# A change to a kernel

A Trainium2 kernel in raw Bass. Each change is traced through the code before it is run; then its result is given, and at the end why.

## The inputs

From the reference program:

~~~python
kernel_name = 'mk_perceiver_d1_seqx_r2_a2e981'
~~~

The reference program's inputs, by name, type and shape:

~~~text
x: float32 [2, 128, 2048]
ctx_4096: float32 [2, 2048, 2048]
L0_xattn_x1_scale: float32 [1]
L0_xattn_x1_zp: float32 [1]
L0_xattn_x2_scale: float32 [1]
L0_xattn_x2_zp: float32 [1]
L0_attn_attn_qkvw: float32 [2048, 6144]
L0_attn_attn_qkvb: float32 [6144]
L0_attn_attn_ow: float32 [2048, 2048]
L0_attn_attn_ob: float32 [2048]
L0_ffn_W_base: float32 [2048, 2048]
L0_ffn_b_base: float32 [2048]
L0_ffn_W_router: float32 [8, 2048]
L0_ffn_A: float32 [8, 16, 2048]
L0_ffn_B: float32 [8, 2048, 16]
~~~

## The kernel

This version passes the check below. Parts that the changes do not touch are left out, as marked.

~~~python
import concourse.bass as bass
from concourse import mybir
from contextlib import ExitStack
B, T, D = 2, 128, 2048
P = 128
HEADS, HD = 32, 64
EXPERTS, RANK = 8, 16
LORA_SCALING = 32.0 / RANK
EPS = 1e-5
KT = D // P
COLS = 512
CH = D // COLS
PIECES = 4
KP = KT // PIECES
PIECE = KP * COLS
GROUPS = HEADS * HD // COLS
TILES = COLS // P
AW = EXPERTS * RANK + EXPERTS
SCALE = HD ** -0.5
ROUND = 1.5 * 2.0 ** 23
QMAX = 255.0
BASE16 = 1024.0
CTX_PIECES = B * CH * PIECES
CTX_SLOTS = 2 * PIECES
HALF_FROM = CTX_PIECES - 2
OW0 = 3 * GROUPS
BASE0 = OW0 + CH
LORA = BASE0 + 1
def perceiver_layer(nc, x_in, ctx_pieces, quant_in, qkv_pieces, qk_bias_in, v_bias_in, ow_pieces, ob_in,
                    base_pieces, base_bias_in, aw_pieces, expert_b_in, out):
    fp32, f32r, fp16, u32 = mybir.dt.float32, mybir.dt.float32r, mybir.dt.float16, mybir.dt.uint32
    u8 = mybir.dt.uint8
    ALU = mybir.AluOpType
    ACT = mybir.ActivationFunctionType
    AX = mybir.AxisListType
    ctx = ExitStack()
    with ctx:
        def sb(name, shape, dt=fp32):
            return ctx.enter_context(nc.sbuf_tensor(name, shape, dt))
        def sem(name):
            return ctx.enter_context(nc.semaphore(name))
        x = sb("x", [P, B, D])
        xT = sb("xT", [P, KT, 2, B * T], f32r)
        xT_hi, xT_lo = xT[:, :, 0, :], xT[:, :, 1, :]
        attT_hi = sb("attT_hi", [P, KT, B * T], f32r)
        attT_lo = sb("attT_lo", [P, KT, B * T], f32r)
        raw = sb("raw", [P, PIECES, PIECE])
        hwT_hi, hwT_lo = (attT_lo[:, i, :] for i in range(2))
        expert_b_hi, expert_b_lo = (attT_hi[:, i * KT // 2:(i + 1) * KT // 2, :].rearrange("p k t -> p (k t)")
                                    for i in range(2))
        with nc.sbuf_tensor("ctx_raw", [P, CTX_SLOTS, PIECE], fp32) as ctx_raw:
            pass
        w_hi = sb("w_hi", [P, PIECES, PIECE], f32r)
        w_lo = sb("w_lo", [P, PIECES, PIECE], f32r)
        group = sb("group", [P, 3, 1024])
        qT = group[:, 0, :].rearrange("p (t n) -> p t n", t=TILES)
        kT = group[:, 1, :].rearrange("p (t n) -> p t n", t=TILES)
        v = group[:, 2, :].rearrange("p (b n) -> p b n", b=B)
        xn = group[:, 0:2, :].rearrange("p a n -> p (a n)")
        xq = group[:, 2, :].bitcast(fp16)
        xq_bytes = group[:, 0, 0:D // 4].bitcast(u8)
        soft = sb("soft", [P, 4, COLS])
        probs = soft[:, 0:2, :]
        probsT = soft[:, 2:4, :]
        xqT = soft[:, :, :].rearrange("p a n -> p (a n)").bitcast(fp16).rearrange(
            "p (b k t) -> p b k t", b=B, k=KT)
        h_part = soft[:, 0, :]
        h = soft[:, 1, :]
        rows = sb("rows", [P, 2, D])
        ctx_q = rows[:, :, :].rearrange("p a n -> p (a n)").bitcast(fp16).rearrange(
            "p (s n) -> p s n", s=PIECES)
        ctx_bytes = rows[:, :, :].rearrange("p a n -> p (a n)").bitcast(u8).rearrange(
            "p (s n two) -> p s n two", s=PIECES, two=2)
        expert_b = rows[:, 1, :]
        ident = sb("ident", [P, P])
        ident_h = sb("ident_h", [P, P], fp16)
        ones_h = sb("ones_h", [P, P], fp16)
        qk_bias = sb("qk_bias", [P, 2 * KT])
        quant = sb("quant", [P, 4])
        quant_col = sb("quant_col", [4, 1])
        quant_rows = sb("quant_rows", [4, P])
        inv_s1, inv_s2, centre, off1, off2, s12, col_scale, off12 = (sb(n, [P, 1]) for n in (
            "inv_s1", "inv_s2", "centre", "off1", "off2", "s12", "col_scale", "off12"))
        row_term = sb("row_term", [P, B])
        row_sum = sb("row_sum", [P, B])
        stats = sb("stats", [P, B, CH, 6])
        mean_var = sb("mean_var", [P, B, 2])
        var_eps, root, inv_root, better, rstd, xq_scale, xq_bias = (sb(n, [P, B]) for n in (
            "var_eps", "root", "inv_root", "better", "rstd", "xq_scale", "xq_bias"))
        row_max, neg_max, exp_sum, inv_sum = (sb(n, [P, 4, TILES]) for n in (
            "row_max", "neg_max", "exp_sum", "inv_sum"))
        expert_ids = sb("expert_ids", [P, EXPERTS])
        top_prob, route_exp, route_prob, one_hot, combine = (sb(n, [P, B, EXPERTS]) for n in (
            "top_prob", "route_exp", "route_prob", "one_hot", "combine"))
        top_id = sb("top_id", [P, B, EXPERTS], u32)
        top_idf = sb("top_idf", [P, B, EXPERTS])
        route_max, route_sum, route_inv, top2_sum, top2_inv = (sb(n, [P, B]) for n in (
            "route_max", "route_sum", "route_inv", "top2_sum", "top2_inv"))
        top2_weight = sb("top2_weight", [P, B, 2])
        ps = ctx.enter_context(nc.psum_tensor("ps", [P, 8, COLS], fp32))
        SET_A, SET_B = 0, 2
        SCORES, PROBST, ATT = 4, 6, 7
        x_in_done = [sem(f"x_in_done{b}") for b in range(B)]
        quant_in_done = sem("quant_in_done")
        quant_ones = sem("quant_ones")
        quant_spread = sem("quant_spread")
        quant_turned = sem("quant_turned")
        ident_ready = sem("ident_ready")
        qk_bias_done = sem("qk_bias_done")
        ctx_in = [sem(f"ctx_in{s}") for s in range(CTX_SLOTS)]
        ctx_half_in = [[sem(f"ctx_half_in{i}{h}") for h in range(2)] for i in range(2)]
        v0_in = [[sem(f"v0_in{j}{h}") for h in range(2)] for j in range(PIECES)]
        weights_in = [sem(f"weights_in{j}") for j in range(PIECES)]
        row_in = [sem(f"row_in{i}") for i in range(2)]
        constants = sem("constants")
        ident_zero = sem("ident_zero")
        setup = sem("setup")
        quant_ready = sem("quant_ready")
        root_arg, root_done = sem("root_arg"), sem("root_done")
        xq_affine = sem("xq_affine")
        xq_scaled = sem("xq_scaled")
        xq_ready = sem("xq_ready")
        xq_summed = sem("xq_summed")
        xq_turned = sem("xq_turned")
        xqT_ready = sem("xqT_ready")
        ctx_even = sem("ctx_even")
        ctx_odd = sem("ctx_odd")
        ctx_clear = sem("ctx_clear")
        ctx_used = sem("ctx_used")
        row_added = sem("row_added")
        x0_stats = sem("x0_stats")
        ctx_summed = sem("ctx_summed")
        sums_added = sem("sums_added")
        x1_ready = sem("x1_ready")
        x1_stats = sem("x1_stats")
        normalised = sem("normalised")
        xn_turned = sem("xn_turned")
        xT_hi_ready = sem("xT_hi_ready")
        xT_ready = sem("xT_ready")
        v0_half_ready = sem("v0_half_ready")
        w_hi_ready = sem("w_hi_ready")
        w_ready = sem("w_ready")
        w_used = sem("w_used")
        m0_done = sem("m0_done")
        qk_part = sem("qk_part")
        qk_stored = sem("qk_stored")
        k0_tile_done, k0_tile_part, k0_tile_stored = sem("k0_tile_done"), sem("k0_tile_part"), sem("k0_tile_stored")
        v_stored = sem("v_stored")
        scored = sem("scored")
        max_ready, neg_max_ready = sem("max_ready"), sem("neg_max_ready")
        exp_ready = sem("exp_ready")
        inv_sum_ready = sem("inv_sum_ready")
        probs_ready = sem("probs_ready")
        probs_turned = sem("probs_turned")
        probsT_ready = sem("probsT_ready")
        att_done = sem("att_done")
        att_hi_ready = sem("att_hi_ready")
        att_ready = sem("att_ready")
        bias_added = sem("bias_added")
        x2_ready = sem("x2_ready")
        x2_stats = sem("x2_stats")
        h_part_ready = sem("h_part_ready")
        h_ready = sem("h_ready")
        route_exps = sem("route_exps")
        route_arg = sem("route_arg")
        hw_ready = sem("hw_ready")
        hw_turned = sem("hw_turned")
        hwT_ready = sem("hwT_ready")
        expert_b_hi_ready = sem("expert_b_hi_ready")
        expert_b_ready = sem("expert_b_ready")
        out_summed = sem("out_summed")
        out_ready = sem("out_ready")
        stored = sem("stored")
        block = ctx.enter_context(nc.Block())
        def ctx_slot(c, j):
            return c % 2 * PIECES + j
        def ctx_bank(n):
            return SET_A if n % 2 else SET_B
        def half_of(half, width=PIECE):
            return slice(half * width // 2, (half + 1) * width // 2)
        def columns(n):
            return bass.ds(n * COLS, COLS)
        @block.sync
        def _(sp):
            sp.dma_start(x[:, 0, :], x_in[0, :, :]).then_inc(x_in_done[0], 16)
            def ctx_piece(c, slot):
                sp.dma_start(ctx_raw[:, slot, :], ctx_pieces[c, slot % PIECES, :, :]).then_inc(ctx_in[slot], 16)
            for slot in range(PIECES):
                ctx_piece(0, slot)
            sp.dma_start(x[:, 1, :], x_in[1, :, :]).then_inc(x_in_done[1], 16)
            for slot in range(PIECES, CTX_SLOTS):
                ctx_piece(1, slot)
            def slot_free(pair, slot):
                sp.wait_ge(ctx_odd if slot % 2 else ctx_even, (pair - 1) * PIECES + slot // 2 + 1)
            last_pair = B * CH // 2 - 1
            with sp.Fori(1, last_pair) as pair:
                for slot in range(CTX_SLOTS):
                    slot_free(pair, slot)
                    ctx_piece(2 * pair + slot // PIECES, slot)
            for slot in range(CTX_SLOTS):
                slot_free(last_pair, slot)
                if slot < CTX_SLOTS - 2:
                    ctx_piece(2 * last_pair + slot // PIECES, slot)
                else:
                    for half in range(2):
                        sp.dma_start(ctx_raw[:, slot, half_of(half)],
                                     ctx_pieces[B * CH - 1, slot % PIECES, :, half_of(half)])\
                          .then_inc(ctx_half_in[slot - CTX_SLOTS + 2][half], 16)
            def straight_piece(source, c, j):
                width = source.shape[-1] // 2
                for h in range(2):
                    part = slice(h * width, (h + 1) * width)
                    sp.dma_start(raw[:, j, part], source[c, j, :, part]).then_inc(weights_in[j], 16)
            def weight_piece(source, c, w, j):
                sp.wait_ge(w_ready, (w - 1) * PIECES + j + 1)
                straight_piece(source, c, j)
            for j in range(PIECES):
                for half in range(2):
                    sp.dma_start(raw[:, j, half_of(half)], qkv_pieces[0, j, :, half_of(half)]).then_inc(v0_in[j][half], 16)
            def halves_piece(c, w, i):
                pair, half = i // 2, i % 2
                sp.wait_ge(w_ready, (w - 1) * PIECES + i + 1)
                for h in range(2):
                    source = qkv_pieces[c, 2 * half + h, :, :].rearrange("p (k n) -> p k n", k=KP)
                    sp.dma_start(raw[:, i, h * PIECE // 2:(h + 1) * PIECE // 2].rearrange("p (k n) -> p k n", k=KP),
                                 source[:, :, pair * COLS // 2:(pair + 1) * COLS // 2]).then_inc(weights_in[i], 16)
            for i in range(PIECES):
                halves_piece(1, 1, i)
            sp.dma_start(qk_bias[:, :], qk_bias_in).then_inc(qk_bias_done, 16)
            for i in range(PIECES):
                halves_piece(2, 2, i)
            with sp.Fori(1, GROUPS) as g:
                for c in range(2):
                    for i in range(PIECES):
                        halves_piece(3 * g + c, 3 * g + c, i)
                for j in range(PIECES):
                    weight_piece(qkv_pieces, 3 * g + 2, 3 * g + 2, j)
            with sp.Fori(0, CH) as c:
                for j in range(PIECES):
                    weight_piece(ow_pieces, c, c + OW0, j)
            for j in range(PIECES):
                weight_piece(base_pieces, 0, BASE0, j)
            for j in range(PIECES):
                weight_piece(aw_pieces, 0, LORA, j)
            with sp.Fori(1, CH) as c:
                for j in range(PIECES):
                    weight_piece(base_pieces, c, c + LORA, j)
            for c in range(CH):
                for b in range(B):
                    sp.wait_ge(out_ready, 2 * c + b + 1)
                    sp.dma_start(out[b, :, c * COLS:(c + 1) * COLS], x[:, b, c * COLS:(c + 1) * COLS])\
                      .then_inc(stored, 16)
            sp.wait_ge(stored, 16 * CH * B)
        @block.gpsimd
        def _(pool):
            def make_ident(m, done):
                pool.affine_select(out=m[:, :], in_=m[:, :], compare_op=ALU.not_equal, fill=1.0, base=0,
                                   pattern=[[-1, P]], channel_multiplier=1).then_inc(done, 1)
            pool.memset(ident[:, :], 0.0).then_inc(ident_zero, 1)
            pool.memset(ident_h[:, :], 0.0).then_inc(ident_zero, 1)
            pool.wait_ge(ident_zero, 2)
            make_ident(ident, ident_ready)
            pool.memset(rows[:, :, :].rearrange("p a n -> p (a n)").bitcast(fp16), BASE16).then_inc(ctx_clear, 1)
            make_ident(ident_h, constants)
            pool.memset(ones_h[:, :], 1.0).then_inc(constants, 1)
            for e in range(EXPERTS):
                ins = pool.memset(expert_ids[:, e:e + 1], float(e))
            ins.then_inc(constants, 1)
            pool.wait_ge(ctx_used, CTX_PIECES)
            pool.wait_ge(w_hi_ready, PIECES)
            pool.dma_start(rows[:, 0, :], v_bias_in.partition_broadcast(P)).then_inc(row_in[0], 16)
            pool.wait_ge(w_used, PIECES)
            pool.dma_start(rows[:, 1, :], ob_in.partition_broadcast(P)).then_inc(row_in[1], 16)
            pool.wait_ge(row_in[1], 16)
            pool.wait_ge(normalised, B)
            pool.wait_ge(w_used, PIECES * (1 + 1))
            for b in range(B):
                pool.tensor_tensor(x[:, b, :], x[:, b, :], rows[:, 1, :], ALU.add).then_inc(bias_added, 1)
            pool.wait_ge(bias_added, B)
            pool.dma_start(expert_b, expert_b_in).then_inc(row_in[1], 16)
            pool.wait_ge(v_stored, B * GROUPS)
            pool.dma_start(rows[:, 0, :], base_bias_in.partition_broadcast(P)).then_inc(row_in[0], 16)
            pool.wait_ge(row_in[0], 32)
            pool.wait_ge(normalised, 2 * B)
            pool.wait_ge(hw_ready, B)
            for n in range(CH):
                for b in range(B):
                    xc = x[:, b, columns(n)]
                    pool.tensor_tensor(xc, xc, rows[:, 0, columns(n)], ALU.add).then_inc(bias_added, 1)
        @block.scalar
        def _(act):
            def ln_root(k, b):
                act.wait_ge(root_arg, k)
                act.activation(root[:, b:b + 1], var_eps[:, b:b + 1], ACT.Sqrt).then_inc(root_done, 1)
            def xq_scale_shift(b):
                act.wait_ge(xq_affine, b + 1)
                if b:
                    act.wait_ge(xq_ready, b)
                    act.wait_ge(xq_summed, b)
                act.activation(xq_bytes, x[:, b, :], ACT.Identity, scale=xq_scale[:, b:b + 1],
                               bias=xq_bias[:, b:b + 1]).then_inc(xq_scaled, 1)
            def xq_sums(b):
                act.wait_ge(xq_ready, b + 1)
                act.activation(xn, xq, ACT.Copy, accum_out=row_sum[:, b:b + 1]).then_inc(xq_summed, 1)
            def xq_copies(b):
                for i in range(2):
                    act.wait_ge(xq_turned, 2 * b + i + 1)
                    act.activation(xqT[:, b, 8 * i:8 * i + 8, :].rearrange("p k t -> p (k t)"),
                                   ps[:, 4 + 2 * b + i, :].bitcast(fp16), ACT.Copy).then_inc(xqT_ready, 1)
            def ctx_quantise(p):
                c, j = p // PIECES, p % PIECES
                act.wait_ge(ctx_in[ctx_slot(c, j)], 16 * (c // 2 + 1))
                if c:
                    act.wait_ge(ctx_used, p - PIECES + 1)
                else:
                    act.wait_ge(ctx_clear, 1)
                act.activation(ctx_bytes[:, j, :, 0], ctx_raw[:, ctx_slot(c, j), :], ACT.Identity,
                               scale=inv_s2[:, 0:1], bias=quant[:, 3:4]).then_inc(ctx_even, 1)
            def add_row_term(b):
                act.wait_ge(quant_ready, b + 2)
                act.activation(x[:, b, :], x[:, b, :], ACT.Identity, bias=row_term[:, b:b + 1]).then_inc(row_added, 1)
            def xT_round(k, b, tiles=range(4)):
                for i in tiles:
                    act.wait_ge(xn_turned, k + i + 1)
                    act.activation(xT_hi[:, 4 * i:4 * i + 4, b * T:(b + 1) * T],
                                   ps[:, 4 + i, :].rearrange("p (k t) -> p k t", k=4), ACT.Copy)\
                       .then_inc(xT_hi_ready, 1)
            act.dma_start(quant_col[:, :], quant_in.rearrange("(p o) -> p o", o=1)).then_inc(quant_in_done, 16)
            act.wait_ge(quant_ones, 1)
            act.wait_ge(quant_in_done, 16)
            act.activation(quant_rows[:, :], quant_rows[:, :], ACT.Copy, scale=quant_col[:, 0:1])\
               .then_inc(quant_spread, 1)
            act.wait_ge(quant_ready, 1)
            ln_root(1, 0)
            ctx_quantise(0)
            xq_scale_shift(0)
            ctx_quantise(2)
            xq_copies(0)
            xq_sums(0)
            ctx_quantise(4)
            ln_root(2, 1)
            ctx_quantise(6)
            add_row_term(0)
            xq_scale_shift(1)
            ctx_quantise(8)
            ctx_quantise(10)
            xq_sums(1)
            ctx_quantise(12)
            ctx_quantise(14)
            xq_copies(1)
            add_row_term(1)
            ctx_quantise(16)
            ctx_quantise(18)
            ln_root(3, 0)
            ctx_quantise(20)
            ctx_quantise(22)
            ctx_quantise(24)
            xT_round(0, 0)
            ctx_quantise(26)
            ctx_quantise(28)
            act.wait_ge(ctx_used, HALF_FROM - PIECES + 1)
            for half in range(2):
                act.wait_ge(ctx_half_in[0][half], 16)
                act.activation(ctx_bytes[:, 2, half_of(half), 0], ctx_raw[:, CTX_SLOTS - 2, half_of(half)], ACT.Identity,
                               scale=inv_s2[:, 0:1], bias=quant[:, 3:4]).then_inc(ctx_even, 1)
            def split_v0(j):
                act.wait_ge(v0_in[j][0], 16)
                act.activation(w_hi[:, j, half_of(0)], raw[:, j, half_of(0)], ACT.Copy).then_inc(v0_half_ready, 1)
                act.wait_ge(v0_in[j][1], 16)
                act.activation(w_hi[:, j, half_of(1)], raw[:, j, half_of(1)], ACT.Copy).then_inc(w_hi_ready, 1)
            def split(w, j, used=None, width=PIECE):
                act.wait_ge(weights_in[j], 32 * w)
                if used is not None:
                    act.wait_ge(w_used, used)
                if width == PIECE:
                    dst, src = w_hi[:, j, :], raw[:, j, :]
                else:
                    dst = w_hi[:, j, 0:2 * width].rearrange("p (k c) -> p k c", k=KP)[:, :, 0:AW]
                    src = raw[:, j, 0:width].rearrange("p (k c) -> p k c", k=KP)
                act.activation(dst, src, ACT.Copy).then_inc(w_hi_ready, 1)
            def split_next(w, j):
                split(w + 1, j, PIECES * w + j + 1)
            def store_part(which, g, w, pair, guard=None):
                act.wait_ge(w_used, PIECES * w + 2 * pair + 2)
                if guard is not None:
                    act.wait_ge(*guard)
                dst, bank = (kT if which else qT), (SET_B if pair else SET_A)
                for i in range(2):
                    t = 2 * pair + i
                    ins = act.activation(dst[:, t, :], ps[:, bank + i, 0:COLS // 2], ACT.Identity,
                                         bias=qk_bias[:, bass.ds(which * KT + g * TILES + t, 1)])
                ins.then_inc(qk_part, 1)
            def exps(g, q):
                act.wait_ge(neg_max_ready, 4 * g + q + 1)
                if q >= 2:
                    act.wait_ge(probs_turned, 4 * g + q - 1)
                for t in range(TILES):
                    ins = act.activation(probs[:, q % 2, t * T:(t + 1) * T],
                                         ps[:, SCORES + q % 2, t * T:(t + 1) * T], ACT.Exp, scale=SCALE,
                                         bias=neg_max[:, q, t:t + 1], accum_out=exp_sum[:, q, t:t + 1])
                ins.then_inc(exp_ready, 1)
            def copy_probsT(g, q):
                act.wait_ge(probs_turned, 4 * g + q + 1)
                if q >= 2:
                    act.wait_ge(att_done, 2 * g + 1)
                act.activation(probsT[:, q % 2, :], ps[:, PROBST, :], ACT.Copy).then_inc(probsT_ready, 1)
            def att_round(g, b):
                act.wait_ge(att_done, 2 * g + b + 1)
                act.activation(attT_hi[:, bass.ds(g * TILES, TILES), b * T:(b + 1) * T],
                               ps[:, ATT, :].rearrange("p (t n) -> p t n", t=TILES), ACT.Copy)\
                   .then_inc(att_hi_ready, 1)
            act.wait_ge(ctx_odd, CTX_PIECES // 2 - 2)
            split_v0(0)
            split_v0(1)
            ln_root(4, 1)
            split_v0(2)
            split_v0(3)
            xT_round(4, 1)
            for j in range(PIECES):
                split_next(0, j)
            act.wait_ge(qk_bias_done, 16)
            for which in range(2):
                w = 1 + which
                split_next(w, 0)
                split_next(w, 1)
                store_part(which, 0, w, 0, None if which else (xn_turned, 8))
                split_next(w, 2)
                if not which:
                    store_part(which, 0, w, 1)
                    split_next(w, 3)
            for t, (done, count), part in ((2, (k0_tile_done, 1), k0_tile_part), (3, (w_used, 3 * PIECES), qk_part)):
                act.wait_ge(done, count)
                act.activation(kT[:, t, :], ps[:, SET_B + t - 2, 0:COLS // 2], ACT.Identity,
                               bias=qk_bias[:, KT + t:KT + t + 1]).then_inc(part, 1)
            split_next(2, 3)
            def attention_1(g, w, store=False):
                exps(g, 0)
                exps(g, 1)
                split_next(w, 0)
                copy_probsT(g, 0)
# ... lines 441 to 448 left out
                copy_probsT(g, 2)
            with act.Fori(1, GROUPS) as g:
                wq = 3 * g
                attention_1(g - 1, wq, store=True)
# ... lines 453 to 483 left out
            for j in range(PIECES):
                split_next(LORA, j)
            act.wait_ge(w_used, PIECES * (LORA + 1))
            for b in range(B):
                act.activation(h_part[:, b * AW:(b + 1) * AW], ps[:, 4 + b, AW:2 * AW], ACT.Copy)\
# ... lines 489 to 498 left out
        def _(dve):
            steps = [0]
            def step(ins):
                steps[0] += 1
                ins.then_inc(setup, 1)
                dve.wait_ge(setup, steps[0])
            def ln_start(k, b):
                step(dve.bn_aggr(mean_var[:, b, :], stats[:, b, :, :].rearrange("p c s -> p (c s)")))
                dve.tensor_scalar(var_eps[:, b:b + 1], mean_var[:, b, 1:2], EPS, None, ALU.add)\
                   .then_inc(root_arg, 1)
            def ln_finish(k, b):
                dve.wait_ge(root_done, k)
                s = slice(b, b + 1)
                step(dve.reciprocal(inv_root[:, s], root[:, s]))
                step(dve.tensor_scalar(better[:, s], var_eps[:, s], inv_root[:, s], root[:, s], ALU.mult, ALU.add))
                step(dve.tensor_scalar(better[:, s], better[:, s], 0.5, None, ALU.mult))
                step(dve.reciprocal(rstd[:, s], better[:, s]))
            def normalise(b):
                dve.tensor_scalar(xn, x[:, b, :], mean_var[:, b, 0:1], rstd[:, b:b + 1], ALU.subtract, ALU.mult)\
                   .then_inc(normalised, 1)
            def quant_terms():
                dve.wait_ge(quant_turned, 1)
                step(dve.tensor_copy(quant[:, :], ps[:, SET_A, 0:4]))
                dve.reciprocal(inv_s1[:, :], quant[:, 0:1])
                dve.reciprocal(inv_s2[:, :], quant[:, 2:3])
                step(dve.tensor_scalar(centre[:, :], quant[:, 1:2], ROUND, ROUND, ALU.add, ALU.subtract))
                step(dve.tensor_scalar(centre[:, :], centre[:, :], 0.0, QMAX, ALU.max, ALU.min))
                dve.tensor_tensor(off1[:, :], centre[:, :], quant[:, 1:2], ALU.subtract)
                step(dve.tensor_tensor(s12[:, :], quant[:, 0:1], quant[:, 2:3], ALU.mult))
                step(dve.tensor_scalar(off2[:, :], quant[:, 3:4], -1.0, -BASE16, ALU.mult, ALU.add))
                dve.tensor_tensor(off12[:, :], s12[:, :], off2[:, :], ALU.mult)
                dve.tensor_tensor(col_scale[:, :], s12[:, :], off1[:, :], ALU.mult).then_inc(quant_ready, 1)
            def ln1_stats(b, n):
                dve.bn_stats(stats[:, b, n, :], x[:, b, n * COLS:(n + 1) * COLS]).then_inc(x0_stats, 1)
            def ln1_start(b):
                dve.wait_ge(x0_stats, CH * (b + 1))
                ln_start(b + 1, b)
            def ln1_affine(b):
                ln_finish(b + 1, b)
                s = slice(b, b + 1)
                step(dve.tensor_scalar(xq_scale[:, s], rstd[:, s], inv_s1[:, 0:1], None, ALU.mult))
                step(dve.tensor_scalar(xq_bias[:, s], xq_scale[:, s], mean_var[:, b, 0:1], -1.0, ALU.mult, ALU.mult))
                dve.tensor_scalar(xq_bias[:, s], xq_bias[:, s], quant[:, 1:2], None, ALU.add).then_inc(xq_affine, 1)
            def ln1_quantise(b):
                dve.wait_ge(xq_scaled, b + 1)
                if b:
                    dve.wait_ge(xq_turned, 2)
                dve.tensor_scalar(xq, xq_bytes, centre[:, 0:1], None, ALU.subtract).then_inc(xq_ready, 1)
            def ctx_quantise(p):
                c, j = p // PIECES, p % PIECES
                dve.wait_ge(ctx_in[ctx_slot(c, j)], 16 * (c // 2 + 1))
                if c:
                    dve.wait_ge(ctx_used, p - PIECES + 1)
                else:
                    dve.wait_ge(ctx_clear, 1)
                dve.tensor_scalar(ctx_bytes[:, j, :, 0], ctx_raw[:, ctx_slot(c, j), :], inv_s2[:, 0:1],
                                  quant[:, 3:4], ALU.mult, ALU.add).then_inc(ctx_odd, 1)
            def x1_update(b, n):
                c = b * CH + n
                xc = x[:, b, columns(n)]
                dve.wait_ge(ctx_summed, c + 1)
# ... lines 560 to 570 left out
            def row_terms(b):
                dve.wait_ge(xq_summed, b + 1)
                step(dve.tensor_scalar(row_term[:, b:b + 1], off1[:, :], float(D), row_sum[:, b:b + 1],
                                       ALU.mult, ALU.add))
                dve.tensor_scalar(row_term[:, b:b + 1], row_term[:, b:b + 1], off12[:, 0:1], None,
                                  ALU.mult).then_inc(quant_ready, 1)
            def xT_rest(k, b, tiles=range(4)):
                for i in tiles:
                    dve.wait_ge(xT_hi_ready, k + i + 1)
                    part = xT_hi[:, 4 * i:4 * i + 4, b * T:(b + 1) * T].bitcast(fp32)
                    dve.tensor_tensor(xT_lo[:, 4 * i:4 * i + 4, b * T:(b + 1) * T],
                                      ps[:, 4 + i, :].rearrange("p (k t) -> p k t", k=4), part,
                                      ALU.subtract).then_inc(xT_ready, 1)
            dve.memset(quant_rows[:, :], 1.0).then_inc(quant_ones, 1)
            quant_terms()
            dve.wait_ge(x_in_done[0], 16)
            for n in range(CH):
                ln1_stats(0, n)
            ln1_start(0)
# ... lines 590 to 593 left out
            dve.wait_ge(x_in_done[1], 16)
            for n in range(CH):
                ln1_stats(1, n)
            ln1_start(1)
# ... lines 598 to 611 left out
            x1_update(0, 3)
            dve.wait_ge(x1_stats, CH)
            ln_start(3, 0)
            ctx_quantise(19)
# ... lines 616 to 625 left out
            x1_update(1, 2)
            dve.wait_ge(ctx_used, CTX_PIECES - PIECES)
            for half in range(2):
                dve.wait_ge(ctx_half_in[1][half], 16)
                dve.tensor_scalar(ctx_bytes[:, 3, half_of(half), 0], ctx_raw[:, CTX_SLOTS - 1, half_of(half)],
                                  inv_s2[:, 0:1], quant[:, 3:4], ALU.mult, ALU.add).then_inc(ctx_odd, 1)
            def split(w, j, width=PIECE):
                dve.wait_ge(w_hi_ready, PIECES * w + j + 1)
                if width == PIECE:
                    dst, src, hi = w_lo[:, j, :], raw[:, j, :], w_hi[:, j, :].bitcast(fp32)
                else:
                    both = w_hi[:, j, 0:2 * width].rearrange("p (k c) -> p k c", k=KP)
                    dst, hi = both[:, :, AW:2 * AW], both[:, :, 0:AW].bitcast(fp32)
                    src = raw[:, j, 0:width].rearrange("p (k c) -> p k c", k=KP)
                dve.tensor_tensor(dst, src, hi, ALU.subtract).then_inc(w_ready, 1)
            x1_update(1, CH - 1)
            dve.wait_ge(x1_stats, 2 * CH)
            ln_start(4, 1)
            split(0, 0)
# ... lines 645 to 651 left out
            def store_v(g, w, bank):
                dve.wait_ge(w_used, PIECES * (w + 1))
                for b in range(B):
                    dve.tensor_tensor(v[:, b, :], ps[:, bank + b, :], rows[:, 0, columns(g)], ALU.add)\
                       .then_inc(v_stored, 1)
            def store_pair(which, g, pair):
                count = 4 * g + 2 * which + pair + 1
                dve.wait_ge(qk_part, count)
                part = (kT if which else qT)[:, 2 * pair:2 * pair + 2, :]
                bank = SET_B if pair else SET_A
                dve.tensor_tensor(part, part, ps[:, bank:bank + 2, COLS // 2:COLS], ALU.add).then_inc(qk_stored, 1)
            dve.wait_ge(row_in[0], 16)
# ... lines 664 to 681 left out
            def maxima(g, q):
                dve.wait_ge(scored, 4 * g + q + 1)
                dve.tensor_reduce(row_max[:, q, :], ps[:, SCORES + q % 2, :].rearrange("p (t n) -> p t n", t=TILES),
                                  AX.X, ALU.max).then_inc(max_ready, 1)
                dve.wait_ge(max_ready, 4 * g + q + 1)
                dve.tensor_scalar(neg_max[:, q, :], row_max[:, q, :], -SCALE, None, ALU.mult)\
                   .then_inc(neg_max_ready, 1)
            def divide_by_sums(g, q):
                dve.wait_ge(exp_ready, 4 * g + q + 1)
                dve.reciprocal(inv_sum[:, q, :], exp_sum[:, q, :]).then_inc(inv_sum_ready, 1)
                dve.wait_ge(inv_sum_ready, 4 * g + q + 1)
                for t in range(TILES):
                    part = probs[:, q % 2, t * T:(t + 1) * T]
                    ins = dve.tensor_scalar(part, part, inv_sum[:, q, t:t + 1], None, ALU.mult)
                ins.then_inc(probs_ready, 1)
            def att_rest(g, b):
                dve.wait_ge(att_hi_ready, 2 * g + b + 1)
                dve.tensor_tensor(attT_lo[:, bass.ds(g * TILES, TILES), b * T:(b + 1) * T],
                                  ps[:, ATT, :].rearrange("p (t n) -> p t n", t=TILES),
                                  attT_hi[:, bass.ds(g * TILES, TILES), b * T:(b + 1) * T].bitcast(fp32),
                                  ALU.subtract).then_inc(att_ready, 1)
            def attention_1(g, w, store=False):
# ... lines 704 to 717 left out
                att_rest(g, 0)
            with dve.Fori(1, GROUPS) as g:
                wq = 3 * g
                attention_1(g - 1, wq, store=True)
# ... lines 722 to 734 left out
            def x2_update(w, c, b, bank, used=None):
                dve.wait_ge(w_used, PIECES * (w + 1) if used is None else used)
                xc = x[:, b, c * COLS:(c + 1) * COLS]
                dve.tensor_tensor(xc, xc, ps[:, bank, :], ALU.add).then_inc(x2_ready, 1)
                updates[0] += 1
                dve.wait_ge(x2_ready, updates[0])
                dve.bn_stats(stats[:, b, c, :], xc).then_inc(x2_stats, 1)
# ... lines 742 to 758 left out
            x2_update(OW0 + 3, 3, 0, SET_A, used=PIECES * (OW0 + 3))
            dve.wait_ge(x2_stats, 2 * CH - 1)
            ln_start(5, 0)
            ln_finish(5, 0)
# ... lines 763 to 766 left out
            x2_update(OW0 + 3, 3, 1, SET_A + 1)
            dve.wait_ge(x2_stats, 2 * CH)
            ln_start(6, 1)
            split(BASE0, 2)
# ... lines 771 to 820 left out
            def out_update(c, bank):
                for b in range(B):
                    dve.wait_ge(bias_added, B + B * c + b + 1)
                    dve.wait_ge(out_summed, B * c + b + 1)
                    xc = x[:, b, c * COLS:(c + 1) * COLS]
                    dve.tensor_tensor(xc, xc, ps[:, bank + b, :], ALU.add).then_inc(out_ready, 1)
# ... lines 827 to 834 left out
        def _(pe):
            def ctx_sums(b, n, bank, j, steps, done=False):
                for k in steps:
                    kt = j * KP + k
                    ins = pe.matmul(ps[:, bank + 1, :], ones_h[:, :], ctx_q[:, j, k * COLS:(k + 1) * COLS],
                                    start=kt == 0, stop=kt == KT - 1)
                if done:
                    ins.then_inc(ctx_summed, 1)
            def ctx_products(b, n, bank, j, steps):
                for k in steps:
                    kt = j * KP + k
                    ins = pe.matmul(ps[:, bank, :], xqT[:, b, kt, :], ctx_q[:, j, k * COLS:(k + 1) * COLS],
                                    start=kt == 0, stop=kt == KT - 1)
                return ins
            def ctx_chunk(b, n, bank0):
                c = b * CH + n
                for j in range(PIECES):
                    quantised = ctx_odd if j % 2 else ctx_even
                    if c * PIECES + j < HALF_FROM:
                        pe.wait_ge(quantised, 2 * c + j // 2 + 1)
                        parts = (range(KP),)
                    else:
                        parts = (range(KP // 2), range(KP // 2, KP))
                    for half, steps in enumerate(parts):
                        if len(parts) > 1:
                            pe.wait_ge(quantised, 2 * c + 2 + half)
                        ctx_sums(b, n, bank0, j, steps, done=steps[-1] == KP - 1 and j == PIECES - 1)
                        ins = ctx_products(b, n, bank0, j, steps)
                    ins.then_inc(ctx_used, 1)
            def turn_xn(k, b):
                pe.wait_ge(normalised, k // 4 + 1)
                for i in range(4):
                    if k:
                        pe.wait_ge(xT_ready, k - 4 + i + 1)
                    elif i >= 2:
                        pe.wait_ge(xqT_ready, 4)
                    for t in range(4):
                        kt = 4 * i + t
                        ins = pe.transpose(ps[:, 4 + i, t * P:(t + 1) * P], xn[:, kt * P:(kt + 1) * P], ident[:, :])
                    ins.then_inc(xn_turned, 1)
            def turn_xq(b):
                pe.wait_ge(xq_ready, b + 1)
                for i in range(2):
                    for t in range(8):
                        kt = 8 * i + t
                        ins = pe.transpose(ps[:, 4 + 2 * b + i, :].bitcast(fp16)[:, t * P:(t + 1) * P],
                                           xq[:, kt * P:(kt + 1) * P], ident_h[:, :])
                    ins.then_inc(xq_turned, 1)
# ... lines 883 to 888 left out
            for b in range(B):
                for n in range(CH):
                    c = b * CH + n
                    if c >= 2:
                        pe.wait_ge(x1_ready, c - 1)
                    ctx_chunk(b, n, ctx_bank(n))
                    if c == 2:
                        turn_xq(1)
                    elif c == CH - 1:
                        pe.wait_ge(xqT_ready, 4)
                    elif c == CH + 1:
                        turn_xn(0, 0)
            HIGH, LOW, ALL = (0, 2), (1,), (0, 1, 2)
            def tokens_piece(lhs_hi, lhs_lo, j, first_bank, batches, closes=True, products=ALL, steps=range(KP)):
                for b in batches:
                    tok = slice(b * T, (b + 1) * T)
                    for k in steps:
                        kt = j * KP + k
                        cols = slice(k * COLS, (k + 1) * COLS)
                        for n in products:
                            a, w = ((lhs_hi, w_hi), (lhs_hi, w_lo), (lhs_lo, w_hi))[n]
                            ins = pe.matmul(ps[:, first_bank + b, :], a[:, kt, tok], w[:, j, cols],
                                            start=kt == 0 and n == 0,
                                            stop=closes and kt == KT - 1 and n == products[-1])
                return ins
            def piece_ready(w, j):
                pe.wait_ge(w_ready, PIECES * w + j + 1)
            def tokens_chunk(lhs_hi, lhs_lo, w, bank):
                for j in range(PIECES):
                    piece_ready(w, j)
                    tokens_piece(lhs_hi, lhs_lo, j, bank, range(B)).then_inc(w_used, 1)
            def features_high(i, t):
                pair, half = i // 2, i % 2
                for k in range(KT // 2):
                    kt = half * KT // 2 + k
                    cols = slice((2 * k + t) * P, (2 * k + t + 1) * P)
                    pe.matmul(ps[:, (SET_B if pair else SET_A) + t, :], w_hi[:, i, cols],
                              xT[:, kt, :, :].rearrange("p a n -> p (a n)"),
                              start=kt == 0, stop=False, skip_group_check=True)
            def features_low(i, t):
                pair, half = i // 2, i % 2
                for k in range(KT // 2):
                    kt = half * KT // 2 + k
                    cols = slice((2 * k + t) * P, (2 * k + t + 1) * P)
                    ins = pe.matmul(ps[:, (SET_B if pair else SET_A) + t, 0:B * T], w_lo[:, i, cols],
                                    xT_hi[:, kt, :], start=False, stop=kt == KT - 1, skip_group_check=True)
                return ins
            def features_piece(w, i):
                pe.wait_ge(w_hi_ready, PIECES * w + i + 1)
                features_high(i, 0)
                features_high(i, 1)
                piece_ready(w, i)
                features_low(i, 0)
                features_low(i, 1).then_inc(w_used, 1)
            def features_first(w, g):
                pe.wait_ge(w_hi_ready, PIECES * w + 1)
                for t in range(B):
                    pe.wait_ge(v_stored, B * (g - 1) + t + 1)
                    features_high(0, t)
                piece_ready(w, 0)
                features_low(0, 0)
                features_low(0, 1).then_inc(w_used, 1)
            pe.wait_ge(x1_ready, 2 * CH - 1)
            pe.wait_ge(xT_ready, 4)
            for j in range(PIECES):
# ... lines 954 to 959 left out
            for j in range(PIECES):
                piece_ready(0, j)
                tokens_piece(xT_hi, xT_lo, j, SET_B, (0,), products=LOW)
                if not j:
                    pe.wait_ge(xT_ready, 8)
                tokens_piece(xT_hi, xT_lo, j, SET_B, (1,)).then_inc(w_used, 1)
            pe.wait_ge(x1_ready, 2 * CH)
            features_piece(1, 0)
            features_piece(1, 1)
# ... lines 969 to 980 left out
            features_high(3, 1)
            features_low(3, 1).then_inc(w_used, 1)
            def scores(g, b, tiles=range(TILES)):
                if b:
                    pe.wait_ge(exp_ready, 4 * g + 2)
                tok = slice(b * T, (b + 1) * T)
                for t in tiles:
                    for odd in range(2):
                        r = slice(HD * odd, HD * (odd + 1))
                        ins = pe.matmul(ps[:, SCORES + odd, t * T:(t + 1) * T], qT[r, t, tok], kT[r, t, tok],
                                        start=True, stop=True)
                        if t == TILES - 1:
                            ins.then_inc(scored, 1)
            def turn_probs(g, q):
                pe.wait_ge(probs_ready, 4 * g + q + 1)
                if q:
                    pe.wait_ge(probsT_ready, 4 * g + q)
                for t in range(TILES):
                    ins = pe.transpose(ps[:, PROBST, t * T:(t + 1) * T], probs[:, q % 2, t * T:(t + 1) * T],
                                       ident[:, :])
                ins.then_inc(probs_turned, 1)
            def attend(g, b):
                pe.wait_ge(probsT_ready, 4 * g + 2 * b + 2)
                pe.wait_ge(v_stored, B * (g + 1))
                if b:
                    pe.wait_ge(att_ready, 2 * g + b)
                for t in range(TILES):
                    for odd in range(2):
                        head = 2 * t + odd
                        ins = pe.matmul(ps[HD * odd:HD * (odd + 1), ATT, t * T:(t + 1) * T],
                                        v[:, b, head * HD:(head + 1) * HD], probsT[:, odd, t * T:(t + 1) * T],
                                        start=True, stop=True)
                ins.then_inc(att_done, 1)
# ... lines 1014 to 1018 left out
            scores(0, 0, range(3, TILES))
            with pe.Fori(1, GROUPS) as g:
                wq = 3 * g
                last = g - 1
# ... lines 1023 to 1043 left out
            def ow_piece(w, j, bank, batches=range(B)):
                piece_ready(w, j)
                return tokens_piece(attT_hi, attT_lo, j, bank, batches)
            last = GROUPS - 1
            pe.wait_ge(att_ready, 2 * last)
            ow_piece(OW0, 0, SET_B).then_inc(w_used, 1)
            turn_probs(last, 0)
            ow_piece(OW0, 1, SET_B).then_inc(w_used, 1)
            turn_probs(last, 1)
            scores(last, 1)
            ow_piece(OW0, 2, SET_B).then_inc(w_used, 1)
            attend(last, 0)
            turn_probs(last, 2)
            ow_piece(OW0 + 1, 0, SET_A).then_inc(w_used, 1)
            turn_probs(last, 3)
            pe.wait_ge(att_ready, 2 * last + 1)
            ow_piece(OW0, 3, SET_B, (0,))
            attend(last, 1)
            ow_piece(OW0 + 1, 1, SET_A).then_inc(w_used, 1)
            pe.wait_ge(att_ready, 2 * last + 2)
            ow_piece(OW0, 3, SET_B, (1,)).then_inc(w_used, 1)
            ow_piece(OW0 + 1, 2, SET_A).then_inc(w_used, 1)
            ow_piece(OW0 + 1, 3, SET_A).then_inc(w_used, 1)
            pe.wait_ge(x2_ready, 2)
            tokens_chunk(attT_hi, attT_lo, OW0 + 2, SET_B)
# ... lines 1069 to 1072 left out
            for j in range(PIECES):
                tokens_piece(attT_hi, attT_lo, j, SET_A, (1,)).then_inc(w_used, 1)
                if j == 2:
                    turn_xn(8, 0)
# ... lines 1077 to 1084 left out
            for j in range(PIECES):
                tokens_piece(xT_hi, xT_lo, j, SET_B, (1,), closes=False).then_inc(w_used, 1)
            for j in range(PIECES):
                piece_ready(LORA, j)
                for b in range(B):
                    for k in range(KP):
                        kt = j * KP + k
                        for n, (a, width) in enumerate(((xT_hi, 2 * AW), (xT_lo, AW))):
                            ins = pe.matmul(ps[:, 4 + b, 0:width], a[:, kt, b * T:(b + 1) * T],
                                            w_hi[:, j, k * 2 * AW:k * 2 * AW + width],
                                            start=kt == 0 and n == 0, stop=kt == KT - 1 and n == 1)
                ins.then_inc(w_used, 1)
            def base_chunk(c, bank, pieces=range(PIECES)):
                for j in pieces:
                    piece_ready(LORA + c, j)
                    tokens_piece(xT_hi, xT_lo, j, bank, range(B), closes=False).then_inc(w_used, 1)
            def add_lora(c, bank, batches=range(B)):
                for b in batches:
                    tok = slice(b * T, (b + 1) * T)
                    for n, (a, w) in enumerate(((hwT_hi, expert_b_hi), (hwT_hi, expert_b_lo), (hwT_lo, expert_b_hi))):
                        ins = pe.matmul(ps[:, bank + b, :], a[:, tok], w[:, c * COLS:(c + 1) * COLS],
                                        start=False, stop=n == 2)
                    ins.then_inc(out_summed, 1)
# ... lines 1108 to 1127 left out
def _in_pieces(w, chunks):
    n = w.shape[1] // chunks
    return w.reshape(PIECES, KP, P, chunks, n).transpose(3, 0, 2, 1, 4).reshape(chunks, PIECES, P, KP * n)
def kernel(x, ctx_4096, L0_xattn_x1_scale, L0_xattn_x1_zp, L0_xattn_x2_scale, L0_xattn_x2_zp, L0_attn_attn_qkvw,
           L0_attn_attn_qkvb, L0_attn_attn_ow, L0_attn_attn_ob, L0_ffn_W_base, L0_ffn_b_base, L0_ffn_W_router,
           L0_ffn_A, L0_ffn_B):
    import numpy as np
    import concourse.bacc as bacc
    from concourse.bass_utils import run_bass_kernel_spmd
    x, ctx_4096, qkvw, qkvb, ow, ob, w_base, b_base, w_router, a, b = (np.asarray(t) for t in (
# ... lines 1138 to 1141 left out
    arrays = {
        "x_in": x,
        "ctx_pieces": np.concatenate([_in_pieces(c, CH) for c in ctx_4096]),
        "quant_in": np.concatenate([np.asarray(t).reshape(1) for t in (
            L0_xattn_x1_scale, L0_xattn_x1_zp, L0_xattn_x2_scale, L0_xattn_x2_zp)]),
        "qkv_pieces": chunks[order],
        "qk_bias_in": qkvb[:2 * D].reshape(2 * KT, P).T,
        "v_bias_in": qkvb[2 * D:],
        "ow_pieces": _in_pieces(ow, CH),
        "ob_in": ob,
        "base_pieces": _in_pieces(w_base.T, CH),
        "base_bias_in": b_base,
        "aw_pieces": _in_pieces(np.concatenate([a.reshape(EXPERTS * RANK, D), w_router]).T, 1),
# ... lines 1155 to 1158 left out
    args = [nc.dram_tensor(n, t.shape, mybir.dt.from_np(t.dtype), kind="ExternalInput").ap()
            for n, t in arrays.items()]
    out = nc.dram_tensor("out", (B, T, D), mybir.dt.float32, kind="ExternalOutput").ap()
# ... lines 1162 to 1165 left out
~~~

## The check

Each version is built for the chip and then run in the instruction-level simulator with its race detector on. The run must end, and the outputs must be finite and agree with the reference within bounds. A version can fail by a data race, a semaphore race, a deadlock, NaN or inf, wrong values, a read of memory that it has not written, or a refusal by the build. The simulator fills memory that was never written with NaN and refuses most reads of bytes that still belong to an earlier tile.

## Change 1, to the kernel above

~~~diff
--- before.py
+++ after.py
@@ -44,13 +44,14 @@
         xT_hi, xT_lo = xT[:, :, 0, :], xT[:, :, 1, :]
         attT_hi = sb("attT_hi", [P, KT, B * T], f32r)
         attT_lo = sb("attT_lo", [P, KT, B * T], f32r)
-        raw = sb("raw", [P, PIECES, PIECE])
         hwT_hi, hwT_lo = (attT_lo[:, i, :] for i in range(2))
         expert_b_hi, expert_b_lo = (attT_hi[:, i * KT // 2:(i + 1) * KT // 2, :].rearrange("p k t -> p (k t)")
                                     for i in range(2))
         with nc.sbuf_tensor("ctx_raw", [P, CTX_SLOTS, PIECE], fp32) as ctx_raw:
             pass
         w_hi = sb("w_hi", [P, PIECES, PIECE], f32r)
+        with nc.sbuf_tensor("raw", [P, PIECES, PIECE], fp32) as raw:
+            pass
         w_lo = sb("w_lo", [P, PIECES, PIECE], f32r)
         group = sb("group", [P, 3, 1024])
         qT = group[:, 0, :].rearrange("p (t n) -> p t n", t=TILES)
@@ -212,14 +213,15 @@
                     part = slice(h * width, (h + 1) * width)
                     sp.dma_start(raw[:, j, part], source[c, j, :, part]).then_inc(weights_in[j], 16)
             def weight_piece(source, c, w, j):
-                sp.wait_ge(w_ready, (w - 1) * PIECES + j + 1)
+                sp.wait_ge(w_used, (w - 1) * PIECES + j + 1)
                 straight_piece(source, c, j)
             for j in range(PIECES):
+                sp.wait_ge(ctx_odd if j % 2 else ctx_even, CTX_PIECES // 2 - 1 if j < 2 else CTX_PIECES // 2 + 1)
                 for half in range(2):
                     sp.dma_start(raw[:, j, half_of(half)], qkv_pieces[0, j, :, half_of(half)]).then_inc(v0_in[j][half], 16)
             def halves_piece(c, w, i):
                 pair, half = i // 2, i % 2
-                sp.wait_ge(w_ready, (w - 1) * PIECES + i + 1)
+                sp.wait_ge(w_used, (w - 1) * PIECES + i + 1)
                 for h in range(2):
                     source = qkv_pieces[c, 2 * half + h, :, :].rearrange("p (k n) -> p k n", k=KP)
                     sp.dma_start(raw[:, i, h * PIECE // 2:(h + 1) * PIECE // 2].rearrange("p (k n) -> p k n", k=KP),
~~~

### Trace

1. Hunks in order.
 - Hunk 1 moves `raw` from its own allocation to a scope that closes at once, between `w_hi` and `w_lo`.
 - Hunk 2a: `weight_piece` waits on `w_used` instead of `w_ready`, with the same count.
 - Hunk 2b: the v0 loads gain a wait on `ctx_even`/`ctx_odd`.
 - Hunk 2c: `halves_piece` waits on `w_used` instead of `w_ready`.

2. Addresses. PIECE is 4*512 = 2048 fp32, or 8 KiB. `ctx_raw` is 8 slots, 64 KiB, and is released at once. `w_hi` takes its first 32 KiB (slots 0-3). `raw` takes the next 32 KiB and is released, then `w_lo` takes the same 32 KiB. So `raw[:, j]`, `w_lo[:, j]` and ctx slot 4+j are one place. Space shrinks by 32 KiB. The new `raw` keeps its name, shape and fp32 type, so its operands stay legal.

3. Does the split survive the alias? DVE runs `dve.tensor_tensor(dst, src, hi, ALU.subtract)` with `dst = w_lo[:, j, :]` and `src = raw[:, j, :]`: exactly in place, with the same elements at the same positions. ACT has already read `raw`, because `dve.wait_ge(w_hi_ready, PIECES * w + j + 1)` stands before it. For LORA the low part goes into `w_hi`, so `raw` is only read. This closes.

4. Do the v0 loads wait long enough for the context? Slot 4 is last read by piece 28, the 15th even piece, and slot 5 by piece 29, the 15th odd one; the wait is 16-1 = 15. Pieces 30 and 31 are done in halves, two increments each, so their counts end at 17, and the wait is 16+1 = 17. The counts match. ACT and DVE place these increments before their first v0 split, so no cycle forms. `w_hi` over slots 0-3 is covered by `act.wait_ge(ctx_odd, CTX_PIECES // 2 - 2)` = 14 for the odd slots (25 and 27), and by ACT's program order together with its wait on PE progress for the even ones.

5. Early reloads. `halves_piece(1, 1, i)` waits for `w_used >= i + 1`. PE increments that after LOW of v0 piece i for both batches, the last reader of `w_lo[:, i]`. `features_piece(w, i)` increments after `features_low(i, 1)`, again the last reader, in index order. The Trainium skill's TensorE page says matmuls complete in program order, so such a count covers earlier matmuls. Part of the group loop is left out; nothing is inferred about it.

6. The new wait needs the n-th increment of `w_used` to come no earlier than the use of piece n. Is that so in the output projection? With N = 4*OW0 = 48 after the last group, PE's printed order is:
 - `ow_piece(OW0, 0..2, SET_B)`: 49, 50, 51;
 - `ow_piece(OW0 + 1, 0, SET_A)`: 52;
 - `ow_piece(OW0, 3, SET_B, (0,))`: no increment;
 - `ow_piece(OW0 + 1, 1, SET_A)`: 53;
 - `ow_piece(OW0, 3, SET_B, (1,))`: 54;
 - `OW0 + 1` pieces 2 and 3: 55, 56.
 So 52 does not mean that OW0 piece 3 is used.

7. What does SP do there? For c = 1, w = 13, j = 3, `weight_piece` waits for 12*4+3+1 = 52. That is met when `OW0 + 1` piece 0 completes. The DMA then writes `raw[:, 3]`, which is `w_lo[:, 3]`. PE has yet to read `w_lo[:, 3]` for OW0 piece 3: batch 0 after `turn_probs(last, 3)` and a wait on `att_ready`, batch 1 after another `att_ready` wait.

8. Does another wait hold the DMA back? SP's earlier loads in this chunk, j = 0, 1, 2, wait for 49, 50, 51, all met by then. `straight_piece` has no wait. PE's `piece_ready(w, j)` was satisfied by the old contents and does not restrain SP. The former `w_ready` wait was safe because `raw` had its own bytes; here the read by PE is the one that matters. Nothing orders the DMA write with these matmul reads. The finding stands.

9. Remaining places. For OW0+2, thresholds 53 to 56 each lie at or after the use of the matching OW0+1 piece: uses fall at 52, 53, 55, 56. OW0+3 and BASE0 increment after the batch 1 matmuls, which follow batch 0. LORA increments after both batches in index order. No wait cycle appears: each load waits for uses that need only earlier loads.

10. Weighing: the alias, the in-place subtract and the context waits hold. The out-of-order `w_used` increment at 52 leaves the reload of piece 3 unordered with two groups of matmul reads on every schedule. Wrong values would be a consequence; the race is expected to be reported first.

Verdict before the run: it fails with a data race (chance of passing: 5 in 100).

### Result

The version failed with a data race.

~~~text
RaceCondition: Single-core race (core 0)
WRITE(raw) without proper synchronization with prior op READ(w_lo) which is PE instruction #2011, but this WRITE is only synchronized with PE instructions through #2005. The current op is SDMA packets on HWDGE queue of SP (qSPDynamicHW) engines 0,1,2,3,4,5,6,7,8,9,10,11,12,13,14,15 (#147 on engine 0).
Prior Instruction I-3306 :  PE Matmult out=[dt.float32@ps_set+1024:[[4096, 128], [1, 512]]] in=[dt.float32r@w_lo_set+6144:[[8192, 128], [1, 512]], dt.float32r@attT_hi_set+3072:[[4096, 128], [1, 128]]] start_tensor_calc=False stop_tensor_calc=False tile_size=(128, 128) tile_position=(0, 0) 
Current Instruction I-420 :  SP DMACopy out=[dt.float32@raw_set+6144:[[8192, 128], [1, 1024]], R64[SP_bcreg0_lo:SP_bcreg0_hi]] in=[dt.float32@ow_pieces_set:R[SP_tmp_418][[2048, 128], [1, 1024]], R64[SP_bcreg0_lo:SP_bcreg0_hi]] queue=qSPDynamicHW mode=Copy oob_is_err=True cce_op=AluOpType.bypass single_packet=False ant_dge_precooked=True  update:S[weights_in3]+=16
~~~

## Trying a fix

Steps 6 and 7 found this fault: PE #2011 is batch 0 of OW0 piece 3 reading `w_lo` at 6144, and SP's reload of `raw` at 6144 waited only for 52. That one reload must wait for 54; a higher count for every chunk would deadlock.

~~~diff
--- before.py
+++ after.py
@@ -238,6 +238,8 @@
                 for j in range(PIECES):
                     weight_piece(qkv_pieces, 3 * g + 2, 3 * g + 2, j)
-            with sp.Fori(0, CH) as c:
+            for c in range(CH):
                 for j in range(PIECES):
+                    if c == 1 and j == PIECES - 1:
+                        sp.wait_ge(w_used, PIECES * OW0 + 6)
                     weight_piece(ow_pieces, c, c + OW0, j)
             for j in range(PIECES):
~~~

Count 54 is raised by the batch 1 matmuls of OW0 piece 3, after batch 0, so both read groups precede the reload. Reaching 54 needs pieces 0 and 1 of OW0+1, which SP loads earlier, and the split of the reloaded piece must already follow 54 because it overwrites `w_hi[:, 3]`; a cycle is unlikely. The unrolled loop keeps the other counts. The remaining risk is a second out-of-order use in the omitted base lines. Chance of passing: 87 in 100.

The patched version passed the check.

The run confirms that the wait for 54 closes the race under the simulator; the patched version was not run on a chip. It cures the fault, keeping the alias and the changed waits. It gives up loading that piece 3 early and holds later SP loads behind it. Reordering PE's `ow_piece` calls was another place. The forecast's claims about the split and about a deadlock rest partly on left-out lines.

## Why change 1 failed

A count on `w_used` names a piece only where PE raises it in piece order; the interleaved `ow_piece` calls do not. Before the change `raw` had its own bytes, so a wait for DVE's subtract on `w_ready` was enough. A chip would be exposed too: the Trainium skill's architecture page says that engines synchronise only through semaphores, and raw next-chunk weights could replace the low part still to be read.

The trace in hindsight. The forecast before the first run was right, and steps 6 to 8 decided it. Recounted, the increments 49 to 56, the thresholds 53 to 56 for OW0+2, and the context counts 15 and 17 hold. Step 6's start of 48 rests on left-out group lines, and step 9's account of batch 0 for OW0+3 and BASE0 rests partly on left-out lines. The patched version keeps the alias and the other `w_used` waits and passes, which supports steps 3 to 5 and 9 in the simulator.

To carry over. When a change aliases a load buffer with a matmul operand and moves the reload wait to the consumer's semaphore, list the consumer's increments in issue order and check that each threshold is reached only after the last read of the bytes that the reload overwrites, especially where two chunks interleave.
